# A change to a kernel

A Trainium2 kernel in raw Bass. Each change is traced through the code before it is run; then its result is given, and at the end why.

## The inputs

From the reference program:

~~~python
kernel_name = 'mk_xattn_seq_d2_seqx_r4_78b9ad'
~~~

The reference program's inputs, by name, type and shape:

~~~text
x: float32 [16, 128, 512]
ctx_2048: float32 [16, 128, 512]
L0_xattn_ln1_w: float32 [512]
L0_xattn_ln1_b: float32 [512]
L0_xattn_ln2_w: float32 [512]
L0_xattn_ln2_b: float32 [512]
L0_xattn_maa_x: float32 [512]
L0_xattn_maa_w1: float32 [512, 160]
L0_xattn_maa_w2: float32 [5, 32, 512]
L0_xattn_maa_stack: float32 [5, 512]
L0_xattn_time_decay: float32 [512]
L0_xattn_decay_w1: float32 [512, 64]
L0_xattn_decay_w2: float32 [64, 512]
L0_xattn_faaaa: float32 [32, 16]
L0_xattn_Wr: float32 [512, 512]
L0_xattn_Wk: float32 [512, 512]
L0_xattn_Wv: float32 [512, 512]
L0_xattn_Wg: float32 [512, 512]
L0_xattn_Wo: float32 [512, 512]
L0_xattn_gn_w: float32 [512]
L0_xattn_gn_b: float32 [512]
L0_xattn_ffn_maa_k: float32 [512]
L0_xattn_ffn_maa_r: float32 [512]
L0_xattn_ffn_Wk: float32 [512, 512]
L0_xattn_ffn_Wr: float32 [512, 512]
L0_xattn_ffn_Wv: float32 [512, 512]
L1_xattn_ln1_scale: float32 [512]
L1_xattn_ln1_offset: float32 [512]
L1_xattn_wq1: float32 [512, 2048]
L1_xattn_bq1: float32 [2048]
L1_xattn_wk1: float32 [512, 2048]
L1_xattn_bk1: float32 [2048]
L1_xattn_wv1: float32 [512, 2048]
L1_xattn_bv1: float32 [2048]
L1_xattn_wo1: float32 [2048, 512]
L1_xattn_bo1: float32 [512]
L1_xattn_bias_k1: float32 [1, 1, 16, 128]
L1_xattn_bias_v1: float32 [1, 1, 16, 128]
L1_xattn_ln2_scale: float32 [512]
L1_xattn_ln2_offset: float32 [512]
L1_xattn_wq2: float32 [512, 2048]
L1_xattn_bq2: float32 [2048]
L1_xattn_wk2: float32 [512, 2048]
L1_xattn_bk2: float32 [2048]
L1_xattn_wv2: float32 [512, 2048]
L1_xattn_bv2: float32 [2048]
L1_xattn_wo2: float32 [2048, 512]
L1_xattn_bo2: float32 [512]
L1_xattn_bias_k2: float32 [1, 1, 16, 128]
L1_xattn_bias_v2: float32 [1, 1, 16, 128]
L1_xattn_ln_mlp_scale: float32 [512]
L1_xattn_ln_mlp_offset: float32 [512]
L1_xattn_w_fc1: float32 [512, 2048]
L1_xattn_b_fc1: float32 [2048]
L1_xattn_w_fc2: float32 [2048, 512]
L1_xattn_b_fc2: float32 [512]
~~~

## The kernel

This version passes the check below. Parts that the changes do not touch are left out, as marked.

~~~python
from contextlib import ExitStack
import numpy as np
import concourse.bass as bass
from concourse import mybir
ALU = mybir.AluOpType
ACT = mybir.ActivationFunctionType
AX = mybir.AxisListType.X
F32 = mybir.dt.float32
FR = mybir.dt.float32r
P = 128
B, L, E = 16, 128, 512
EC = E // P
NQ = B // 4
QT = 4 * L
# ... lines 15 to 20 left out
VEC_NAMES = ["ln1_w", "ln1_b", "ln2_w", "ln2_b", "maa_x", "stack0", "stack1", "stack2", "stack3", "stack4",
             "time_decay", "faaaa", "gn_w", "gn_b", "ffn_maa_k", "ffn_maa_r",
             "s1", "o1", "s2", "o2", "s3", "o3"]
VEC = {n: i * EC for i, n in enumerate(VEC_NAMES)}
NV = len(VEC_NAMES) * EC
class Steps:
    def __init__(self, engine, sem, base=0):
        self.engine, self.sem, self.base, self.n = engine, sem, base, 0
    def link(self, instruction):
        self.n += 1
        instruction.then_inc(self.sem, 1)
        self.engine.wait_ge(self.sem, self.base + self.n)
def mm3(pe, out, lhs, rhs, first, last):
    pe.matmul(out, lhs[0], rhs[0], start=first, stop=False)
    pe.matmul(out, lhs[0], rhs[1], start=False, stop=False)
    return pe.matmul(out, lhs[1], rhs[0], start=False, stop=last)
# ... lines 37 to 42 left out
        ins = v.bn_aggr(mv[:, b, :], stats[:, b, :])
    ins.then_inc(stats_ready, 1)
def layernorm_dve(v, x4, xn4, stats, mv, std, rstd, bn_done, stats_ready, std_ready, xn0_ready, n, link):
    layernorm_stats(v, x4, stats, mv, rstd, bn_done, stats_ready, n)
    v.wait_ge(std_ready, n + 1)
    link(v.reciprocal(rstd[:, :], std[:, :]))
    for b in range(4):
        v.tensor_scalar(xn4[:, b, :], x4[:, b, :], mv[:, b, 0:1], rstd[:, b:b + 1], ALU.subtract,
                        ALU.mult).then_inc(xn0_ready, 1)
def time_mix(nc, io, x2):
# ... lines 53 to 55 left out
    with ExitStack() as ctx:
        def sb(n, s, d=F32):
            return ctx.enter_context(nc.sbuf_tensor("tm_" + n, s, d))
        def ps(n, s):
            return ctx.enter_context(nc.psum_tensor("tm_" + n, s, F32))
        def sem(n):
            return ctx.enter_context(nc.semaphore("tm_" + n))
        vec = sb("vec", [P, NV])
        ident = sb("ident", [P, P])
# ... lines 65 to 79 left out
        xq = sb("xq", [P, 4, E])
        stats = sb("stats", [P, 4, 6])
        mv = sb("mv", [P, 4, 2])
        std = sb("std", [P, 4])
        rstd = sb("rstd", [P, 4])
        s0 = sb("s0", [P, EC, HS, 4])
        xn = sb("xn", [P, EC, 4, L + 1])
        sx = sb("sx", [P, EC, QT])
        xf = sb("xf", [P, EC, QT])
        x_hi = sb("x_hi", [P, EC, QT], FR)
        x_lo = sb("x_lo", [P, EC, QT], FR)
# ... lines 91 to 102 left out
        const_in, small_in = sem("const_in"), sem("small_in")
        w_in, w_hi_ready, w_ready = [sem("w_in0"), sem("w_in1")], sem("w_hi_ready"), sem("w_ready")
        x_in, s0_in, res_in, x2_out, quad_done = sem("x_in"), sem("s0_in"), sem("res_in"), sem("x2_out"), sem("quad_done")
        bn_done = sem("bn_done")
        stats_ready, std_ready, xn0_ready = sem("stats_ready"), sem("std_ready"), sem("xn0_ready")
        xnT_full, xn_ready, prev_ready = sem("xnT_full"), sem("xn_ready"), sem("prev_ready")
        xf_ready, hi_ready, split_ready, x_used = sem("xf_ready"), sem("hi_ready"), sem("split_ready"), sem("x_used")
# ... lines 110 to 112 left out
        dve_step, v_hi_ready, v_split_ready = sem("dve_step"), sem("v_hi_ready"), sem("v_split_ready")
# ... lines 114 to 119 left out
        ready = sem("ready")
# ... lines 121 to 124 left out
        raw = [rr, gg]
# ... lines 126 to 128 left out
        DVE_STEPS = 1 + 4 + 8 + 3
# ... lines 130 to 145 left out
        def _(sp):
# ... lines 147 to 153 left out
            sp.dma_start(xq[:], io["x"][0:4].rearrange("b t e -> t b e")).then_inc(x_in, 16)
            for j in range(5):
                if j >= 2:
                    sp.wait_ge(w_ready, 2 + j - 1)
                sp.dma_start(raw[j % 2][:], io["l0w"][j]).then_inc(w_in[j % 2], 16)
            def quad(q, last):
                if not isinstance(q, int) or q > 0:
                    sp.wait_ge(scanned, q * (2 * HALVES))
                sp.dma_start(s0[:], io["s0"][bass.ds(q, 1)].rearrange("a p c d b -> (a p) c d b")).then_inc(s0_in, 16)
                if not last:
                    sp.wait_ge(xn0_ready, q * 4 + 4)
                    sp.dma_start(xq[:], io["x"][bass.ds(q * 4 + 4, 4)].rearrange("b t e -> t b e")).then_inc(x_in, 16)
                sp.wait_ge(acc_full, q * 4 + 4)
                sp.dma_start(sx[:], io["x"][bass.ds(q * 4, 4)].rearrange("b t e -> t b e")).then_inc(res_in, 16)
                sp.wait_ge(quad_done, q + 1)
                sp.dma_start(x2[bass.ds(q * 4, 4)].rearrange("b t e -> t b e"), sx[:]).then_inc(x2_out, 16)
# ... lines 170 to 173 left out
            sp.wait_ge(x2_out, NQ * 16 + 16)
        @block.gpsimd
        def _(gp):
            gp.memset(eps[:], EPS).then_inc(ready, 1)
            gp.memset(wd[:], 0.0).then_inc(ready, 1)
            gp.memset(kk[:, :, :, 0:1], 1.0).then_inc(ready, 1)
            gp.memset(vv[:, :, :, 0:1], 0.0).then_inc(ready, 1)
            gp.memset(h5e[0:1, 0:1], 0.0).then_inc(x2_out, 16)
            with gp.Fori(0, NQ) as q:
                for t in range(HALVES):
                    if t >= 4:
                        gp.wait_ge(rs_used, q * HALVES + (t - 3))
                    gp.wait_ge(scanned, q * (2 * HALVES) + 2 * (t + 1))
                    g = t // 8
                    gp.tensor_tensor(prod[t % 4], state[t % 2], rr[:, g:g + 1, :].broadcast_to([P, 2, QT]), ALU.mult).then_inc(rs_ready, 1)
        @block.scalar
        def _(act):
            act.wait_ge(small_in, 48)
            act.activation(spread_v[:].rearrange("p a b -> p (a b)"), raw_spread, ACT.Copy).then_inc(w_hi_ready, 1)
            act.activation(lora1[0][:], raw_lora1, ACT.Copy).then_inc(w_hi_ready, 1)
            act.activation(dec1[0][:], raw_dec1, ACT.Copy).then_inc(w_hi_ready, 1)
            for j in range(5):
                act.wait_ge(w_in[j % 2], 16 * (j // 2 + 1))
                act.activation(w_hi[:, j], raw[j % 2][:], ACT.Copy).then_inc(w_hi_ready, 1)
            act.wait_ge(ready, 4)
            act.wait_ge(const_in, N_CONST)
            act.wait_ge(w_ready, 7)
            with act.Fori(0, NQ) as q:
                def hi(j, c):
                    act.wait_ge(xf_ready, q * (4 * J) + (4 * j + c + 1))
                    if j > 0:
                        x_used_wait(act, q, j - 1, c)
                    act.activation(x_hi[:, c, :], xf[:, c, :], ACT.Copy).then_inc(hi_ready, 1)
                def decay(f):
# ... lines 208 to 211 left out
                    act.activation(ew[:], pj[(3 + f) % 2][:], ACT.Exp, bias=vec[:, col:col + 1]).then_inc(pj_free, 1)
                    act.wait_ge(pj_free, q * 7 + (3 + f + 1))
                    act.activation(wd[:, f, :, 1:L], quad3(ew[:])[:, :, 0:L - 1], ACT.Exp, scale=-1.0).then_inc(ew_ready, 1)
                def evacuate(j):
                    for f in range(EC):
# ... lines 217 to 219 left out
                        elif j == 3:
                            ins = act.activation(kk[:, f, :, 1:L + 1], quad3(vb[:, f, :]), ACT.Copy)
                        elif j == 4:
                            ins = act.activation(vv[:, f, :, 1:L + 1], quad3(vb[:, f, :]), ACT.Copy)
# ... lines 224 to 226 left out
                act.wait_ge(stats_ready, q + 1)
                act.activation(std[:, :], mv[:, :, 1], ACT.Sqrt, bias=eps[:]).then_inc(std_ready, 1)
                for c in range(EC):
                    act.wait_ge(xnT_full, q * 4 + (c + 1))
                    act.activation(xn[:, c, :, 1:L + 1], quad3(vb[:, c, :]), ACT.Identity,
                                   bias=vec[:, VEC["ln1_b"] + c:VEC["ln1_b"] + c + 1],
                                   scale=vec[:, VEC["ln1_w"] + c:VEC["ln1_w"] + c + 1]).then_inc(xn_ready, 1)
# ... lines 234 to 257 left out
                for c in range(EC):
                    act.activation(quad3(x_hi[:, c, :]), vv[:, c, :, 0:L], ACT.Copy).then_inc(v_hi_ready, 1)
                act.wait_ge(s0_in, q * 16 + 16)
                for t in range(HALVES):
                    act.wait_ge(vb_full, q * HALVES + (t + 1))
                    d = 2 * (t % 8)
                    act.activation(vb[:, 2 * (t % 2):2 * (t % 2) + 2, 0:QT:L], s0[:, t // 8, d:d + 2, :], ACT.Copy).then_inc(s0_set, 1)
                for c in range(EC):
                    act.wait_ge(cent_ready, q * 4 + (c + 1))
                    act.activation(quad3(xf[:, c, :]), vv[:, c, :, 1:L + 1], ACT.Square).then_inc(sq_ready, 1)
                act.wait_ge(var_full, q + 1)
                act.activation(ew[:], mx[0][:], ACT.Sqrt, bias=eps[:]).then_inc(gstd_ready, 1)
                for c in range(EC):
                    act.wait_ge(y_ready, q * 4 + (c + 1))
                    act.activation(x_hi[:, c, :], xf[:, c, :], ACT.Copy).then_inc(y_hi_ready, 1)
        @block.vector
        def _(v):
            v.wait_ge(w_hi_ready, 3)
            v.tensor_tensor(lora1[1][:], raw_lora1, lora1[0][:], ALU.subtract).then_inc(w_ready, 1)
            v.tensor_tensor(dec1[1][:], raw_dec1, dec1[0][:], ALU.subtract).then_inc(w_ready, 1)
            for j in range(5):
                v.wait_ge(w_hi_ready, 3 + j + 1)
                v.tensor_tensor(w_lo[:, j], raw[j % 2][:], w_hi[:, j], ALU.subtract).then_inc(w_ready, 1)
            v.wait_ge(ready, 4)
            v.wait_ge(const_in, N_CONST)
            v.wait_ge(w_ready, 7)
            with v.Fori(0, NQ) as q:
                steps = Steps(v, dve_step, q * DVE_STEPS)
                link = steps.link
                v.wait_ge(x_in, q * 16 + 16)
                layernorm_dve(v, xq, xf, stats, mv, std, rstd, bn_done, stats_ready, std_ready, xn0_ready, q, link)
                v.tensor_copy(xn[:, :, :, 0], prev[:, :, bass.ds(q * 4, 4)]).then_inc(prev_ready, 1)
                v.wait_ge(prev_ready, q + 1)
                v.wait_ge(x2_out, q * 16 + 16)
                for c in range(EC):
                    v.wait_ge(xn_ready, q * 4 + (c + 1))
                    link(v.tensor_tensor(quad3(sx[:, c, :]), xn[:, c, :, 0:L], xn[:, c, :, 1:L + 1], ALU.subtract))
                    if c == 0:
                        v.wait_ge(xnT_full, q * 4 + 4)
                    m = VEC["maa_x"] + c
                    v.scalar_tensor_tensor(out=quad3(xf[:, c, :]), in0=quad3(sx[:, c, :]), scalar=vec[:, m:m + 1],
                                           in1=xn[:, c, :, 1:L + 1], op0=ALU.mult, op1=ALU.add).then_inc(xf_ready, 1)
                def lo(j, c):
                    v.wait_ge(hi_ready, q * (4 * J) + (4 * j + c + 1))
                    v.tensor_tensor(x_lo[:, c, :], xf[:, c, :], x_hi[:, c, :], ALU.subtract).then_inc(split_ready, 1)
                for c in range(EC):
                    lo(0, c)
                for j in range(1, J):
                    for c in range(EC):
                        s = VEC["stack%d" % MIX[j]] + c
                        n = (j - 1) * 4 + c
                        v.wait_ge(split_ready, q * (4 * J) + (4 * (j - 1) + c + 1))
                        v.wait_ge(mx_full, q * 20 + (n + 1))
                        v.scalar_tensor_tensor(out=xf[:, c, :], in0=mx[n % 2][:], scalar=vec[:, s:s + 1],
                                               in1=sx[:, c, :], op0=ALU.add, op1=ALU.mult).then_inc(mx_free, 1)
# ... lines 313 to 315 left out
                        v.tensor_tensor(quad3(xf[:, c, :]), quad3(xf[:, c, :]), xn[:, c, :, 1:L + 1], ALU.add).then_inc(xf_ready, 1)
                    lo(j, EC - 1)
                v.wait_ge(f_free, q * 16 + 8)
                for c in range(EC):
                    u = VEC["faaaa"] + c
                    v.scalar_tensor_tensor(out=quad3(sx[:, c, :]), in0=quad3(rr[:, c, :]), scalar=vec[:, u:u + 1],
                                           in1=kk[:, c, :, 1:L + 1], op0=ALU.mult, op1=ALU.mult).then_inc(ruk_ready, 1)
                for c in range(EC):
                    v.wait_ge(v_hi_ready, q * 4 + (c + 1))
                    v.tensor_tensor(quad3(x_lo[:, c, :]), vv[:, c, :, 0:L], quad3(x_hi[:, c, :]), ALU.subtract).then_inc(v_split_ready, 1)
                v.wait_ge(v_split_ready, q * 4 + 4)
                for c in range(EC):
                    v.wait_ge(bonus_full, q * 4 + (c + 1))
                    v.tensor_tensor(vv[:, c, :, 1:L + 1], quad3(pj[c % 2][:]), vv[:, c, :, 1:L + 1], ALU.mult).then_inc(bonus_used, 1)
                v.wait_ge(bonus_used, q * 4 + 4)
                def add_bonus(g):
                    v.wait_ge(acc_full, q * 4 + (g + 1))
                    v.tensor_tensor(vv[:, g, :, 1:L + 1], quad3(mx[g % 2][:]), vv[:, g, :, 1:L + 1], ALU.add).then_inc(att_ready, 1)
                for t in range(HALVES):
# ... lines 335 to 338 left out
                    v.tensor_tensor(pair4, pair4, kk[:, g:g + 1, :, 0:L].broadcast_to([P, 2, 4, L]), ALU.mult).then_inc(kv_ready, 1)
# ... lines 340 to 342 left out
                    for d in range(2):
                        v.tensor_tensor_scan(state[t % 2][:, d, :], wd[:, g].rearrange("p b t -> p (b t)"), pair[:, d, :], 0.0,
                                             ALU.mult, ALU.add).then_inc(scanned, 1)
# ... lines 346 to 349 left out
                for c in range(EC):
                    v.wait_ge(mean_full, q * 4 + (c + 1))
                    v.tensor_tensor(vv[:, c, :, 1:L + 1], vv[:, c, :, 1:L + 1], quad3(pj[c % 2][:]), ALU.subtract).then_inc(cent_ready, 1)
                v.wait_ge(gstd_ready, q + 1)
                v.reciprocal(ew[:], ew[:]).then_inc(grstd_ready, 1)
                for c in range(EC):
                    v.wait_ge(unpacked, q * 4 + (c + 1))
                    link(v.tensor_tensor(quad3(xf[:, c, :]), vv[:, c, :, 1:L + 1], quad3(vb[:, c, :]), ALU.mult))
                    w, b_ = VEC["gn_w"] + c, VEC["gn_b"] + c
                    link(v.tensor_scalar(xf[:, c, :], xf[:, c, :], vec[:, w:w + 1], vec[:, b_:b_ + 1], ALU.mult, ALU.add))
                    v.tensor_tensor(xf[:, c, :], xf[:, c, :], gg[:, c, :], ALU.mult).then_inc(y_ready, 1)
                    if c > 0:
                        v.wait_ge(y_hi_ready, q * 4 + c)
                        v.tensor_tensor(x_lo[:, c - 1, :], xf[:, c - 1, :], x_hi[:, c - 1, :], ALU.subtract).then_inc(y_split_ready, 1)
                v.wait_ge(y_hi_ready, q * 4 + EC)
                v.tensor_tensor(x_lo[:, EC - 1, :], xf[:, EC - 1, :], x_hi[:, EC - 1, :], ALU.subtract).then_inc(y_split_ready, 1)
                v.wait_ge(res_in, q * 16 + 16)
                for b in range(4):
                    v.wait_ge(wo_full, q * 4 + (b + 1))
                    ins = v.tensor_tensor(sx[:, b, :], sx[:, b, :], wo_bank[b][:], ALU.add)
                    if b < 3:
                        link(ins)
                ins.then_inc(quad_done, 1)
                assert steps.n == DVE_STEPS
        @block.tensor
        def _(pe):
            pe.wait_ge(const_in, N_CONST)
            pe.wait_ge(w_ready, 7)
            with pe.Fori(0, NQ) as q:
                def mix(j, c):
                    if j >= J:
                        return
                    m, n = MIX[j], (j - 1) * 4 + c
                    if n >= 2:
                        pe.wait_ge(mx_free, q * 20 + (n - 1))
                    if m < 4:
                        lhs, rhs = lora2[32 * m:32 * m + 32, c * P:(c + 1) * P], h5[32 * m:32 * m + 32, :]
                    else:
                        lhs, rhs = lora2e[:, c * P:(c + 1) * P], h5e[:]
                    pe.matmul(mx[n % 2][:], lhs, rhs, start=True, stop=True).then_inc(mx_full, 1)
                def stage(j, c):
                    pe.wait_ge(split_ready, q * (4 * J) + (4 * j + c + 1))
                    x = (x_hi[:, c, :], x_lo[:, c, :])
                    first, last = c == 0, c == EC - 1
                    if j == 0:
                        for k, rows in ((0, P), (1, LORA)):
                            ins = mm3(pe, pj[k][0:rows, :], [t[:, c, k * P:k * P + rows] for t in lora1], x, first, last)
                            if last:
                                ins.then_inc(pj_full, 1)
                    elif j == 1:
                        if first:
                            pe.wait_ge(pj_free, q * 7 + 1)
                        ins = mm3(pe, pj[0][0:64, :], [t[:, c, :] for t in dec1], x, first, last)
                        if last:
                            ins.then_inc(pj_full, 1)
                    else:
                        for f in range(EC):
                            if first and j > 2:
                                pe.wait_ge(f_free, q * 16 + ((j - 3) * 4 + f + 1))
                            ins = mm3(pe, vb[:, f, :], [t[:, j - 2, c, f * P:(f + 1) * P] for t in (w_hi, w_lo)], x, first, last)
# ... lines 410 to 416 left out
                for b in range(4):
                    pe.wait_ge(xn0_ready, q * 4 + (b + 1))
                    for c in range(EC):
                        ins = pe.transpose(vb[:, c, b * P:(b + 1) * P], xf[:, b, c * P:(c + 1) * P], ident[:])
                        if b == 3:
                            ins.then_inc(xnT_full, 1)
# ... lines 423 to 425 left out
                for c in range(EC):
                    mix(1, c)
                for j in range(1, J):
# ... lines 429 to 432 left out
                    mix(j + 1, 0)
                    mix(j + 1, 1)
# ... lines 435 to 437 left out
                    mix(j + 1, 2)
# ... lines 439 to 441 left out
                    mix(j + 1, 3)
# ... lines 443 to 446 left out
                for c in range(EC):
# ... lines 448 to 452 left out
                    pe.matmul(pj[c % 2][:], head_sum[:], sx[:, c, :], start=True, stop=True).then_inc(bonus_full, 1)
                def spread(t):
# ... lines 455 to 460 left out
                    for e in range(2):
                        d = 2 * (t % 8) + e
                        pe.matmul(vb[:, 2 * (t % 2) + e, :], spread_v[:, d, :], x_hi[:, g, :], start=True, stop=False)
                        ins = pe.matmul(vb[:, 2 * (t % 2) + e, :], spread_v[:, d, :], x_lo[:, g, :], start=False, stop=True)
# ... lines 465 to 472 left out
                        ins = pe.matmul(mx[g % 2][:], pick_k[:, HS - 1 - d:HS - 1 - d + P], prod[t % 4][:, e, :], start=d == 0, stop=d == 15)
                    ins.then_inc(rs_used, 1)
                    if t % 8 == 7:
                        pe.wait_ge(rs_used, q * HALVES + (t + 1))
                        pe.nop().then_inc(acc_full, 1)
                pe.wait_ge(f_free, q * 16 + 16)
                spread(0)
                spread(1)
                for t in range(HALVES):
                    spread(t + 2)
                    if t >= 1:
                        accumulate(t - 1)
                accumulate(HALVES - 1)
                for c in range(EC):
                    pe.wait_ge(att_ready, q * 4 + (c + 1))
                    if c >= 2:
                        pe.wait_ge(cent_ready, q * 4 + (c - 1))
                    pe.matmul(pj[c % 2][:], head_mean[:], vv[:, c, :, 1:L + 1], start=True, stop=True).then_inc(mean_full, 1)
                for c in range(EC):
                    pe.wait_ge(sq_ready, q * 4 + (c + 1))
                    ins = pe.matmul(mx[0][32 * c:32 * c + 32, :], head_mean4[:], xf[:, c, :], start=True, stop=True)
                ins.then_inc(var_full, 1)
                pe.wait_ge(grstd_ready, q + 1)
                for c in range(EC):
                    pe.matmul(vb[:, c, :], unpack[:, c, :], ew[:], start=True, stop=True).then_inc(unpacked, 1)
                for c in range(EC):
                    pe.wait_ge(y_split_ready, q * 4 + (c + 1))
                    for b in range(4):
                        ins = mm3(pe, wo_bank[b][:], (x_hi[:, c, b * P:(b + 1) * P], x_lo[:, c, b * P:(b + 1) * P]),
                                  (w_hi[:, 4, c, :], w_lo[:, 4, c, :]), c == 0, c == EC - 1)
                        if c == EC - 1:
                            ins.then_inc(wo_full, 1)
def channel_mix(nc, io, x2, x3):
    with ExitStack() as ctx:
        def sb(n, s, d=F32):
            return ctx.enter_context(nc.sbuf_tensor("cm_" + n, s, d))
        def ps(n, s):
            return ctx.enter_context(nc.psum_tensor("cm_" + n, s, F32))
        def sem(n):
            return ctx.enter_context(nc.semaphore("cm_" + n))
        vec = sb("vec", [P, NV])
        ident = sb("ident", [P, P])
        prev = sb("prev", [P, EC, B])
        eps = sb("eps", [P, 1])
# ... lines 517 to 557 stand in the diff
            gp.memset(eps[:], EPS).then_inc(ready, 1)
# ... lines 559 to 667 stand in the diff
    RING = 2
    STAGE = 6 * 16 + 4 * 16 + HT + 2
    HALF = 2 * STAGE + 4 * 16
    KW = L + 2
    BANK_TR, BANK_SC, BANK_PV, BANK_BV = 2, 4, 6, 7
    LN_BANKS = (2, 3, 6, 7)
    ORDER = (0, 1, 2, 3, 4, 5)
    ORDER_FIRST = (1, 3, 4, 5, 0, 2)
    HV = {"bq": 0, "bk": 1, "bv": 2, "bias_k": 3, "bias_v": 4}
    with ExitStack() as ctx:
        def sb(n, s, d=F32):
            return ctx.enter_context(nc.sbuf_tensor("ca_" + n, s, d))
        def two(n, s):
            return (sb(n + "_hi", s, FR), sb(n + "_lo", s, FR))
        def sem(n):
            return ctx.enter_context(nc.semaphore("ca_" + n))
        vec = sb("vec", [P, NV])
        hv = sb("hv", [P, 11 * NH])
        ident = sb("ident", [P, P])
        eps = sb("eps", [P, 1])
        bo = sb("bo", [P, 3, E])
        bias_k = two("bias_k", [P, 2 * NH])
        c2 = two("ctx", [P, EC, HT * L])
        h2 = two("h", [P, EC, HT * L])
        xres = sb("xres", [P, HT, E])
        lt = sb("lt", [P, 4, E])
        lh = sb("lh", [P, EC, QT])
        stats = sb("stats", [P, 4, 6])
        mv = sb("mv", [P, 4, 2])
        std = sb("std", [P, 4])
        rstd = sb("rstd", [P, 4])
        sq, sk, sv = sb("sq", [P, EC, 256]), sb("sk", [P, EC, 256]), sb("sv", [P, EC, 256])
        so = sb("so", [P, 2, E])
        gelu = sk[:].rearrange("p (k a) m -> p k (a m)", k=2)
        wq, wk, wv = two("wq", [P, EC, 256]), two("wk", [P, EC, 256]), two("wv", [P, EC, 256])
        wo = two("wo", [P, 2, E])
        qT = [two("q%d" % i, [P, QT]) for i in range(2)]
        kT = [two("k%d" % i, [P, 4, KW]) for i in range(2)]
        vT = two("v", [P, 4, 256])
        pr = [sb("pr%d" % i, [P, 4, KW]) for i in range(2)]
        pT = [two("pt%d" % i, [P, QT]) for i in range(2)]
        cT = [two("ct%d" % i, [P, QT]) for i in range(2)]
# ... lines 710 to 716 left out
        bvs = sb("bvs", [NH, E])
        pbT = sb("pbT", [NH, HT * L])
        ps = ctx.enter_context(nc.psum_tensor("ca_ps", [P, 8, QT], F32))
        const_in, ready, bk_hi, bk_split = sem("const_in"), sem("ready"), sem("bk_hi"), sem("bk_split")
        x_in, c_in, out_done = [[sem("%s%d" % (n, quad)) for quad in range(2)] for n in ("x_in", "c_in", "out_done")]
# ... lines 722 to 725 left out
        bn_done, stats_ready, std_ready, xn0_ready = sem("bn_done"), sem("stats_ready"), sem("std_ready"), sem("xn0_ready")
        ln_step, lnT_full, lh_ready, h_hi, h_split = sem("ln_step"), sem("lnT_full"), sem("lh_ready"), sem("h_hi"), sem("h_split")
# ... lines 728 to 752 left out
        def attention_slots(engine, h, st, first_slot, slot, last_slot):
            first_slot(Slot(h, st, 0, 0, attn=False))
            slot(Slot(h, st, 0, 1))
            with engine.Fori(1, G) as g:
# ... lines 757 to 768 left out
        def mlp_slots(engine, h, slot, second_norm, next_ctx):
# ... lines 770 to 773 left out
            with engine.Fori(1, G) as g:
# ... lines 775 to 780 left out
        def head_col(st, kind, g, hd):
            return hv[:, bass.ds(g * 2 + ((st * 5 + HV[kind]) * NH + hd), 1)]
        block = ctx.enter_context(nc.Block())
        @block.sync
        def _(sp):
            for tile, name in ((vec, "vec"), (ident, "ident"), (hv, "head_vec"), (bo, "bo")):
                sp.dma_start(tile[:], io[name]).then_inc(const_in, 16)
# ... lines 788 to 790 left out
            for quad, tile in ((0, lh), (1, lt)):
                sp.dma_start(tile[:], io["ctxT"][:, :, quad * QT:(quad + 1) * QT]).then_inc(c_in[quad], 16)
            with sp.Fori(0, 2) as h:
                for quad in range(2):
                    sp.wait_ge(out_done[quad], h * 16 + 16)
                    sp.dma_start(xres[:, quad * 4:quad * 4 + 4, :],
                                 x3[bass.ds(h * HT + quad * 4, 4)].rearrange("b t e -> t b e")).then_inc(x_in[quad], 16)
                for st in range(2):
                    with sp.Fori(0, G) as g:
                        gq, gk = h * 24 + (st * 8 + g), h * 16 + (st * 8 + g)
                        sp.wait_ge(wv_split, gk + 1)
                        sp.dma_start(sv[:], io["wv"][bass.ds(g + (st * 8 + 1), 1)].rearrange("a p c m -> (a p) c m")).then_inc(wv_in, 16)
                        sp.wait_ge(wo_split, gq + 1)
                        sp.dma_start(so[:], io["wo"][bass.ds(g + st * 8, 1)].rearrange("a p c m -> (a p) c m")).then_inc(wo_in, 16)
                        sp.wait_ge(wq_split, (gq + 1) * 2)
                        sp.dma_start(sq[:], io["wq"][bass.ds(g + (st * 8 + 1), 1)].rearrange("a p c m -> (a p) c m")).then_inc(wq_in, 16)
                        sp.wait_ge(wk_split, gk + 1)
                        sp.dma_start(sk[:], io["wk"][bass.ds(g + (st * 8 + 1), 1)].rearrange("a p c m -> (a p) c m")).then_inc(wk_in, 16)
                def mlp_weights(g):
                    gq = h * 24 + (16 + g)
                    sp.wait_ge(wo_split, gq + 1)
                    sp.dma_start(so[:], io["wo"][bass.ds(g + 16, 1)].rearrange("a p c m -> (a p) c m")).then_inc(wo_in, 16)
                    sp.wait_ge(wq_split, (gq + 1) * 2)
                    sp.dma_start(sq[:], io["wq"][bass.ds(g + 17, 1)].rearrange("a p c m -> (a p) c m")).then_inc(wq_in, 16)
                def other_ctx(quad):
                    sp.dma_start(lh[:], io["ctxT"][:, :, bass.ds(h * (-HT * L) + (HT * L + quad * QT), QT)]).then_inc(c_in[quad], 16)
# ... lines 817 to 822 left out
                with sp.Fori(2, G) as g:
                    mlp_weights(g)
                for quad in range(2):
                    sp.wait_ge(evacuated, h * HALF + (HALF + RING - 4 * (1 - quad)))
                    sp.dma_start(out[bass.ds(h * HT + quad * 4, 4)].rearrange("b t e -> t b e"),
                                 xres[:, quad * 4:quad * 4 + 4, :]).then_inc(out_done[quad], 16)
# ... lines 829 to 831 left out
        def _(gp):
            gp.memset(eps[:], EPS).then_inc(ready, 1)
            gp.memset(dbias[:], 0.0).then_inc(ready, 1)
            for hd in range(2):
                gp.memset(kT[hd][0][:, :, L + 1:KW].bitcast(F32), 0.0).then_inc(ready, 1)
                gp.memset(kT[hd][1][:, :, L + 1:KW].bitcast(F32), 0.0).then_inc(ready, 1)
            for s, n in ((out_done[0], 16), (out_done[1], 16), (wo_split, 1), (evacuated, RING), (exp_done, 1),
                         (ct_split, 1), (tr_full, 2)):
                gp.memset(pb[0:1, 0, 0:1], 0.0).then_inc(s, n)
                gp.drain()
            gp.wait_ge(const_in, 64)
            with gp.Fori(0, 2) as h:
                for st in range(3):
                    for quad in range(2):
                        gp.wait_ge(xn0_ready, (h * 3 + st) * 8 + (quad * 4 + 4))
                        for b in range(quad * 4, quad * 4 + 4):
                            ins = gp.tensor_tensor(xres[:, b, :], xres[:, b, :], bo[:, st, :], ALU.add)
                        ins.then_inc(bo_added, 1)
        @block.scalar
        def _(act):
            def split_q(gq, k):
                act.wait_ge(wq_in, (gq + 1) * 16)
                act.activation(wq[0][:, :, k * P:(k + 1) * P], sq[:, :, k * P:(k + 1) * P], ACT.Copy).then_inc(wq_hi, 1)
            def split_one(w, raw, w_in, w_hi, g):
                act.wait_ge(w_in, (g + 1) * 16)
                act.activation(w[0][:], raw[:], ACT.Copy).then_inc(w_hi, 1)
            def project_hi(S, i):
# ... lines 859 to 861 left out
                if k >= 4:
                    act.activation(vT[0][:, (k - 4) * 2:(k - 4) * 2 + 2, :].rearrange("p b m -> p (b m)"), src, ACT.Copy).then_inc(p_hi, 1)
# ... lines 864 to 879 left out
            def probs_hi(S, hd):
                act.wait_ge(tr_full, S.n * 2 + (hd - 1 + 2))
                act.activation(pT[hd][0][:], ps[:, BANK_TR + hd, :], ACT.Copy).then_inc(pt_hi, 1)
# ... lines 883 to 886 left out
            def roots(j, quad):
                act.wait_ge(stats_ready, j * 2 + (quad + 1))
                act.activation(std[:, :], mv[:, :, 1], ACT.Sqrt, bias=eps[:]).then_inc(std_ready, 1)
            def h_his(st, j, quad):
# ... lines 891 to 893 left out
                for c in (2, 3):
                    w, b_ = VEC["s%d" % (st + 1)] + c, VEC["o%d" % (st + 1)] + c
                    act.activation(lh[:, c, :], ps[:, LN_BANKS[c], :], ACT.Identity, bias=vec[:, b_:b_ + 1],
                                   scale=vec[:, w:w + 1]).then_inc(lh_act, 1)
                for c in range(EC):
# ... lines 899 to 902 left out
                    act.activation(h2[0][:, c, quad * QT:(quad + 1) * QT], lh[:, c, :], ACT.Copy).then_inc(h_hi, 1)
            def ctx_hi(quad, tile, n):
                act.wait_ge(c_in[quad], n * 16 + 16)
                act.activation(c2[0][:, :, quad * QT:(quad + 1) * QT], tile[:], ACT.Copy).then_inc(c_hi, 1)
            def first_slot(S):
# ... lines 908 to 913 left out
                if S.st > 0:
                    roots(j, 1)
                project_hi(S, 2)
                project_hi(S, 3)
                if S.st == 0:
                    roots(j, 0)
                    roots(j, 1)
# ... lines 921 to 924 left out
            def last_slot(S):
                act.wait_ge(ring_full, S.ring)
                exps(S, 0)
                act.activation(bvs[:], ps[0:NH, BANK_BV, :], ACT.Copy).then_inc(bvs_ready, 1)
# ... lines 929 to 931 left out
                roots(S.h * 3 + (S.st + 1), 0)
# ... lines 933 to 958 left out
            def mlp_slot(S):
# ... lines 960 to 963 left out
                if S.proj:
                    for k in range(2):
# ... lines 966 to 968 left out
                        act.activation(gelu[:, k, :], ps[:, BANK_SC + k, :], ACT.Gelu,
                                       bias=hv[:, bass.ds(S.g * 2 + (10 * NH + k), 1)]).then_inc(gelu_ready, 1)
# ... lines 971 to 973 left out
                        act.activation(S.u[k][0][:], gelu[:, k, :], ACT.Copy).then_inc(u_hi, 1)
            act.wait_ge(const_in, 64)
            act.activation(bias_k[0][:].rearrange("p (s h) -> p s h", s=2),
                           hv[:, 0:10 * NH].rearrange("p (s k h) -> p s k h", s=2, k=5)[:, :, HV["bias_k"], :], ACT.Copy).then_inc(bk_hi, 1)
            act.wait_ge(ready, 6)
# ... lines 979 to 990 left out
        def _(v):
            def split_q(gq, k):
                v.wait_ge(wq_hi, gq * 2 + (k + 1))
                v.tensor_tensor(wq[1][:, :, k * P:(k + 1) * P], sq[:, :, k * P:(k + 1) * P], wq[0][:, :, k * P:(k + 1) * P],
                                ALU.subtract).then_inc(wq_split, 1)
            def split_one(w, raw, w_hi, w_split, g):
                v.wait_ge(w_hi, g + 1)
                v.tensor_tensor(w[1][:], raw[:], w[0][:], ALU.subtract).then_inc(w_split, 1)
            def add_output(idx, b, bank):
                v.wait_ge(ring_full, idx + 1)
                v.tensor_tensor(xres[:, b, :], xres[:, b, :], ps[:, bank, :], ALU.add).then_inc(evacuated, 1)
            def project_lo(S, i):
# ... lines 1003 to 1005 left out
                if k >= 4:
                    tiles = [t[:, (k - 4) * 2:(k - 4) * 2 + 2, :].rearrange("p b m -> p (b m)") for t in vT]
                    v.tensor_tensor(tiles[1], src, tiles[0], ALU.subtract).then_inc(evacuated, 1)
                    return
                hd = k // 2
                if k % 2 == 0:
                    v.scalar_tensor_tensor(out=qT[hd][1][:], in0=src, scalar=head_col(S.st, "bq", S.g, hd),
                                           in1=qT[hd][0][:], op0=ALU.add, op1=ALU.subtract).then_inc(evacuated, 1)
                else:
# ... lines 1015 to 1018 left out
                    v.scalar_tensor_tensor(out=kT[hd][1][:, :, 0:L], in0=src.rearrange("p (b t) -> p b t", b=4),
                                           scalar=head_col(S.st, "bk", S.g, hd), in1=kT[hd][0][:, :, 0:L],
                                           op0=ALU.add, op1=ALU.subtract).then_inc(evacuated, 1)
# ... lines 1022 to 1230 left out
            def transpose(S, hd):
                pe.wait_ge(norm_done, S.n * 2 + (hd - 1))
                for b in range(4):
                    ins = pe.transpose(ps[:, BANK_TR + hd, b * L:(b + 1) * L], pr[hd][:, b, 0:L], ident[:])
                ins.then_inc(tr_full, 1)
# ... lines 1236 to 1350 left out
def build(nc, io, out):
    x2 = nc.dram_tensor("x2_dram", (B, L, E), F32, kind="Internal").ap()
    time_mix(nc, io, x2)
    x3 = nc.dram_tensor("x3_dram", (B, L, E), F32, kind="Internal").ap()
# ... lines 1355 to 1418 left out
~~~

## The check

Each version is built for the chip and then run in the instruction-level simulator with its race detector on. The run must end, and the outputs must be finite and agree with the reference within bounds. A version can fail by a data race, a semaphore race, a deadlock, NaN or inf, wrong values, a read of memory that it has not written, or a refusal by the build. The simulator fills memory that was never written with NaN and refuses most reads of bytes that still belong to an earlier tile.

## Change 1, to the kernel above

~~~diff
--- before.py
+++ after.py
@@ -517,41 +517,52 @@
         w_hi = sb("w_hi", [P, 3, EC, E], FR)
         w_lo = sb("w_lo", [P, 3, EC, E], FR)
         xq = sb("xq", [P, 4, E])
+        xres = sb("xres", [P, 4, E])
         stats = sb("stats", [P, 4, 6])
         mv = sb("mv", [P, 4, 2])
         std = sb("std", [P, 4])
         rstd = sb("rstd", [P, 4])
+        lnx = sb("lnx", [P, 4, E])
         xn = sb("xn", [P, EC, 4, L + 1])
         sx = sb("sx", [P, EC, QT])
         xf = [sb("xk", [P, EC, QT]), sb("xr", [P, EC, QT])]
         x_hi = [sb("xk_hi", [P, EC, QT], FR), sb("xr_hi", [P, EC, QT], FR)]
         x_lo = [sb("xk_lo", [P, EC, QT], FR), sb("xr_lo", [P, EC, QT], FR)]
+        relu = sb("relu", [P, EC, QT])
+        k2_hi = sb("k2_hi", [P, EC, QT], FR)
+        k2_lo = sb("k2_lo", [P, EC, QT], FR)
         gate = sb("gate", [P, 4, E])
+        gy = sb("gy", [P, 4, E])
         tr = ps("tr", [P, 4, QT])
         mm = ps("mm", [P, 4, QT])
         const_in, w_in, w_hi_ready, w_ready = sem("const_in"), [sem("w_in%d" % j) for j in range(3)], sem("w_hi_ready"), sem("w_ready")
-        x_in, x3_out, quad_done, ready = sem("x_in"), sem("x3_out"), sem("quad_done"), sem("ready")
+        x_in, res_in, x3_out, added, ready = sem("x_in"), sem("res_in"), sem("x3_out"), sem("added"), sem("ready")
         bn_done, stats_ready, std_ready, xn0_ready = sem("bn_done"), sem("stats_ready"), sem("std_ready"), sem("xn0_ready")
-        xnT_full, xn_ready, prev_ready = sem("xnT_full"), sem("xn_ready"), sem("prev_ready")
-        xf_ready, hi_ready, split_ready = sem("xf_ready"), sem("hi_ready"), sem("split_ready")
-        k_full, r_full, y_full = sem("k_full"), sem("r_full"), sem("y_full")
+        ln_step, xnT_full, xn_ready, prev_ready = sem("ln_step"), sem("xnT_full"), sem("xn_ready"), sem("prev_ready")
+        sx_ready, xf_ready, hi_ready, split_ready = sem("sx_ready"), sem("xf_ready"), sem("hi_ready"), sem("split_ready")
+        k_full, r_full, y_full, relu_ready = sem("k_full"), sem("r_full"), sem("y_full"), sem("relu_ready")
         k2_ready, k2_hi_ready, k2_split_ready = sem("k2_ready"), sem("k2_hi_ready"), sem("k2_split_ready")
-        gate_ready, gated, dve_step = sem("gate_ready"), sem("gated"), sem("dve_step")
-        DVE_STEPS = 1 + 4 + 4 + 3
+        gate_ready, gated = sem("gate_ready"), sem("gated")
+        raw = [gate, relu, gy]
         block = ctx.enter_context(nc.Block())
         @block.sync
         def _(sp):
-            raw = [gate, xf[0], xf[1]]
+            sp.dma_start(xq[:], x2[0:4].rearrange("b t e -> t b e")).then_inc(x_in, 16)
             for tile, name in ((vec, "vec"), (ident, "ident"), (prev, "prev0")):
                 sp.dma_start(tile[:], io[name]).then_inc(const_in, 16)
             for j in range(3):
                 sp.dma_start(raw[j][:], io["l0w"][5 + j]).then_inc(w_in[j], 16)
-            with sp.Fori(0, NQ) as q:
-                sp.wait_ge(quad_done, q + 1)
+            def load_and_store(q, more):
+                if more:
+                    sp.wait_ge(xn0_ready, q * 4 + 4)
+                    sp.dma_start(xq[:], x2[bass.ds(q * 4 + 4, 4)].rearrange("b t e -> t b e")).then_inc(x_in, 16)
                 sp.wait_ge(x3_out, q * 16 + 16)
-                sp.dma_start(xq[:], x2[bass.ds(q * 4, 4)].rearrange("b t e -> t b e")).then_inc(x_in, 16)
-                sp.wait_ge(quad_done, q + 2)
-                sp.dma_start(x3[bass.ds(q * 4, 4)].rearrange("b t e -> t b e"), xq[:]).then_inc(x3_out, 16)
+                sp.dma_start(xres[:], x2[bass.ds(q * 4, 4)].rearrange("b t e -> t b e")).then_inc(res_in, 16)
+                sp.wait_ge(added, q * 4 + 4)
+                sp.dma_start(x3[bass.ds(q * 4, 4)].rearrange("b t e -> t b e"), xres[:]).then_inc(x3_out, 16)
+            with sp.Fori(0, NQ - 1) as q:
+                load_and_store(q, True)
+            load_and_store(NQ - 1, False)
             sp.wait_ge(x3_out, NQ * 16 + 16)
         @block.gpsimd
         def _(gp):
@@ -559,109 +570,166 @@
             gp.memset(sx[0:1, 0, 0:1], 0.0).then_inc(x3_out, 16)
         @block.scalar
         def _(act):
-            raw = [gate, xf[0], xf[1]]
-            for j in range(3):
+            def split_w(j):
                 act.wait_ge(w_in[j], 16)
                 act.activation(w_hi[:, j], raw[j][:], ACT.Copy).then_inc(w_hi_ready, 1)
-            act.wait_ge(const_in, 48)
-            act.wait_ge(ready, 1)
-            act.wait_ge(w_ready, 3)
-            with act.Fori(0, NQ) as q:
+            def roots(q):
                 act.wait_ge(stats_ready, q + 1)
                 act.activation(std[:, :], mv[:, :, 1], ACT.Sqrt, bias=eps[:]).then_inc(std_ready, 1)
+            def normalised(q):
                 act.wait_ge(xnT_full, q + 1)
                 for c in range(EC):
                     act.activation(xn[:, c, :, 1:L + 1], tr[:, c, :].rearrange("p (b t) -> p b t", b=4), ACT.Identity,
                                    bias=vec[:, VEC["ln2_b"] + c:VEC["ln2_b"] + c + 1],
                                    scale=vec[:, VEC["ln2_w"] + c:VEC["ln2_w"] + c + 1]).then_inc(xn_ready, 1)
-                for j in range(2):
-                    for c in range(EC):
-                        act.wait_ge(xf_ready, q * 8 + 4 * j + c + 1)
-                        act.activation(x_hi[j][:, c, :], xf[j][:, c, :], ACT.Copy).then_inc(hi_ready, 1)
-                for c in range(EC):
-                    act.wait_ge(k2_ready, q * 4 + c + 1)
-                    act.activation(x_hi[0][:, c, :], xf[0][:, c, :], ACT.Copy).then_inc(k2_hi_ready, 1)
-                for b in range(4):
-                    act.wait_ge(r_full, q * 4 + b + 1)
+            def mix_hi(q, j):
+                for c in range(EC):
+                    act.wait_ge(xf_ready, q * 8 + (4 * j + c + 1))
+                    act.activation(x_hi[j][:, c, :], xf[j][:, c, :], ACT.Copy).then_inc(hi_ready, 1)
+            def square(q):
+                for c in range(EC):
+                    act.wait_ge(k_full, q * 4 + (c + 1))
+                    act.activation(relu[:, c, :], mm[:, c, :], ACT.Relu).then_inc(relu_ready, 1)
+                for c in range(EC):
+                    act.wait_ge(k2_ready, q * 4 + (c + 1))
+                    act.activation(k2_hi[:, c, :], xf[0][:, c, :], ACT.Copy).then_inc(k2_hi_ready, 1)
+            def gates(q):
+                for b in range(4):
+                    act.wait_ge(r_full, q * 4 + (b + 1))
                     act.activation(gate[:, b, :], tr[:, b, :], ACT.Sigmoid).then_inc(gate_ready, 1)
+            split_w(0)
+            act.wait_ge(ready, 1)
+            roots(0)
+            act.wait_ge(const_in, 48)
+            normalised(0)
+            mix_hi(0, 0)
+            split_w(1)
+            mix_hi(0, 1)
+            split_w(2)
+            act.wait_ge(w_ready, 3)
+            with act.Fori(0, NQ - 1) as q:
+                roots(q + 1)
+                square(q)
+                normalised(q + 1)
+                mix_hi(q + 1, 0)
+                gates(q)
+                mix_hi(q + 1, 1)
+            square(NQ - 1)
+            gates(NQ - 1)
         @block.vector
         def _(v):
-            raw = [gate, xf[0], xf[1]]
-            v.memset(std[:], 1.0).then_inc(quad_done, 1)
-            for j in range(3):
+            def split_w(j):
                 v.wait_ge(w_hi_ready, j + 1)
                 v.tensor_tensor(w_lo[:, j], raw[j][:], w_hi[:, j], ALU.subtract).then_inc(w_ready, 1)
-            v.wait_ge(const_in, 48)
-            v.wait_ge(w_ready, 3)
-            with v.Fori(0, NQ) as q:
-                steps = Steps(v, dve_step, q * DVE_STEPS)
-                link = steps.link
+            def link(q):
+                def step(ins):
+                    ins.then_inc(ln_step, 1)
+                    v.wait_ge(ln_step, q + 1)
+                return step
+            def norm(q):
                 v.wait_ge(x_in, q * 16 + 16)
-                layernorm_dve(v, xq, xf[0], stats, mv, std, rstd, bn_done, stats_ready, std_ready, xn0_ready, q, link)
+                layernorm_dve(v, xq, lnx, stats, mv, std, rstd, bn_done, stats_ready, std_ready, xn0_ready, q, link(q))
+            def shift(q):
                 v.tensor_copy(xn[:, :, :, 0], prev[:, :, bass.ds(q * 4, 4)]).then_inc(prev_ready, 1)
                 v.wait_ge(prev_ready, q + 1)
                 for c in range(EC):
-                    v.wait_ge(xn_ready, q * 4 + c + 1)
-                    link(v.tensor_tensor(sx[:, c, :].rearrange("p (b t) -> p b t", b=4), xn[:, c, :, 0:L],
-                                         xn[:, c, :, 1:L + 1], ALU.subtract))
-                for j, name in ((0, "ffn_maa_k"), (1, "ffn_maa_r")):
-                    for c in range(EC):
-                        if j == 0 and c == 0:
-                            v.wait_ge(xnT_full, q + 1)
-                        m = VEC[name] + c
-                        v.scalar_tensor_tensor(out=xf[j][:, c, :].rearrange("p (b t) -> p b t", b=4),
-                                               in0=sx[:, c, :].rearrange("p (b t) -> p b t", b=4), scalar=vec[:, m:m + 1],
-                                               in1=xn[:, c, :, 1:L + 1], op0=ALU.mult, op1=ALU.add).then_inc(xf_ready, 1)
-                    for c in range(EC):
-                        v.wait_ge(hi_ready, q * 8 + 4 * j + c + 1)
-                        v.tensor_tensor(x_lo[j][:, c, :], xf[j][:, c, :], x_hi[j][:, c, :], ALU.subtract).then_inc(split_ready, 1)
-                v.wait_ge(k_full, q * 4 + 4)
-                for c in range(EC):
-                    link(v.tensor_copy(sx[:, c, :], mm[:, c, :]))
-                    v.scalar_tensor_tensor(out=xf[0][:, c, :], in0=mm[:, c, :], scalar=0.0, in1=sx[:, c, :],
-                                           op0=ALU.max, op1=ALU.mult).then_inc(k2_ready, 1)
-                for c in range(EC):
-                    v.wait_ge(k2_hi_ready, q * 4 + c + 1)
-                    v.tensor_tensor(x_lo[0][:, c, :], xf[0][:, c, :], x_hi[0][:, c, :], ALU.subtract).then_inc(k2_split_ready, 1)
-                for b in range(4):
-                    v.wait_ge(gate_ready, q * 4 + b + 1)
-                    v.wait_ge(y_full, q * 4 + b + 1)
-                    v.tensor_tensor(sx[:, b, :], gate[:, b, :], mm[:, b, :], ALU.mult).then_inc(gated, 1)
-                    v.wait_ge(gated, q * 4 + b + 1)
-                    ins = v.tensor_tensor(xq[:, b, :], xq[:, b, :], sx[:, b, :], ALU.add)
-                    if b < 3:
-                        link(ins)
-                ins.then_inc(quad_done, 1)
-                assert steps.n == DVE_STEPS
+                    v.wait_ge(xn_ready, q * 4 + (c + 1))
+                    v.tensor_tensor(sx[:, c, :].rearrange("p (b t) -> p b t", b=4), xn[:, c, :, 0:L],
+                                    xn[:, c, :, 1:L + 1], ALU.subtract).then_inc(sx_ready, 1)
+            def mix(q, j, name):
+                for c in range(EC):
+                    v.wait_ge(sx_ready, q * 4 + (c + 1))
+                    m = VEC[name] + c
+                    v.scalar_tensor_tensor(out=xf[j][:, c, :].rearrange("p (b t) -> p b t", b=4),
+                                           in0=sx[:, c, :].rearrange("p (b t) -> p b t", b=4), scalar=vec[:, m:m + 1],
+                                           in1=xn[:, c, :, 1:L + 1], op0=ALU.mult, op1=ALU.add).then_inc(xf_ready, 1)
+                for c in range(EC):
+                    v.wait_ge(hi_ready, q * 8 + (4 * j + c + 1))
+                    v.tensor_tensor(x_lo[j][:, c, :], xf[j][:, c, :], x_hi[j][:, c, :], ALU.subtract).then_inc(split_ready, 1)
+            def square(q):
+                for c in range(EC):
+                    v.wait_ge(relu_ready, q * 4 + (c + 1))
+                    v.tensor_tensor(xf[0][:, c, :], relu[:, c, :], relu[:, c, :], ALU.mult).then_inc(k2_ready, 1)
+                for c in range(EC):
+                    v.wait_ge(k2_hi_ready, q * 4 + (c + 1))
+                    v.tensor_tensor(k2_lo[:, c, :], xf[0][:, c, :], k2_hi[:, c, :], ALU.subtract).then_inc(k2_split_ready, 1)
+            def add(q):
+                v.wait_ge(res_in, q * 16 + 16)
+                for b in range(4):
+                    v.wait_ge(gate_ready, q * 4 + (b + 1))
+                    v.wait_ge(y_full, q * 4 + (b + 1))
+                    v.tensor_tensor(gy[:, b, :], gate[:, b, :], mm[:, b, :], ALU.mult).then_inc(gated, 1)
+                    v.wait_ge(gated, q * 4 + (b + 1))
+                    v.tensor_tensor(xres[:, b, :], xres[:, b, :], gy[:, b, :], ALU.add).then_inc(added, 1)
+            v.memset(std[:], 1.0)
+            norm(0)
+            split_w(0)
+            v.wait_ge(const_in, 48)
+            shift(0)
+            mix(0, 0, "ffn_maa_k")
+            split_w(1)
+            mix(0, 1, "ffn_maa_r")
+            split_w(2)
+            with v.Fori(0, NQ - 1) as q:
+                v.wait_ge(xnT_full, q + 1)
+                norm(q + 1)
+                square(q)
+                shift(q + 1)
+                v.wait_ge(k2_split_ready, q * 4 + 4)
+                mix(q + 1, 0, "ffn_maa_k")
+                v.wait_ge(gate_ready, q * 4 + 4)
+                mix(q + 1, 1, "ffn_maa_r")
+                add(q)
+            square(NQ - 1)
+            add(NQ - 1)
         @block.tensor
         def _(pe):
-            pe.wait_ge(const_in, 48)
-            pe.wait_ge(w_ready, 3)
-            with pe.Fori(0, NQ) as q:
-                for b in range(4):
-                    pe.wait_ge(xn0_ready, q * 4 + b + 1)
+            def transpose(q):
+                for b in range(4):
+                    pe.wait_ge(xn0_ready, q * 4 + (b + 1))
                     for c in range(EC):
-                        ins = pe.transpose(tr[:, c, b * P:(b + 1) * P], xf[0][:, b, c * P:(c + 1) * P], ident[:])
+                        ins = pe.transpose(tr[:, c, b * P:(b + 1) * P], lnx[:, b, c * P:(c + 1) * P], ident[:])
                 ins.then_inc(xnT_full, 1)
+            def keys(q):
                 for f in range(EC):
                     for c in range(EC):
-                        pe.wait_ge(split_ready, q * 8 + c + 1)
+                        pe.wait_ge(split_ready, q * 8 + (c + 1))
                         ins = mm3(pe, mm[:, f, :], (w_hi[:, 0, c, f * P:(f + 1) * P], w_lo[:, 0, c, f * P:(f + 1) * P]),
                                   (x_hi[0][:, c, :], x_lo[0][:, c, :]), c == 0, c == EC - 1)
                     ins.then_inc(k_full, 1)
-                pe.wait_ge(xn_ready, q * 4 + 4)
-                for b in range(4):
+            def receptances(q, busy):
+                for b in range(4):
+                    if busy:
+                        pe.wait_ge(xn_ready, q * 4 + (4 + b + 1))
                     for c in range(EC):
-                        pe.wait_ge(split_ready, q * 8 + 4 + c + 1)
+                        pe.wait_ge(split_ready, q * 8 + (4 + c + 1))
                         ins = mm3(pe, tr[:, b, :], (x_hi[1][:, c, b * P:(b + 1) * P], x_lo[1][:, c, b * P:(b + 1) * P]),
                                   (w_hi[:, 1, c, :], w_lo[:, 1, c, :]), c == 0, c == EC - 1)
                     ins.then_inc(r_full, 1)
+            def values(q):
                 for b in range(4):
                     for c in range(EC):
                         pe.wait_ge(k2_split_ready, q * 4 + (c + 1 if b == 0 else 4))
-                        ins = mm3(pe, mm[:, b, :], (x_hi[0][:, c, b * P:(b + 1) * P], x_lo[0][:, c, b * P:(b + 1) * P]),
+                        ins = mm3(pe, mm[:, b, :], (k2_hi[:, c, b * P:(b + 1) * P], k2_lo[:, c, b * P:(b + 1) * P]),
                                   (w_hi[:, 2, c, :], w_lo[:, 2, c, :]), c == 0, c == EC - 1)
                     ins.then_inc(y_full, 1)
+            pe.wait_ge(const_in, 48)
+            transpose(0)
+            pe.wait_ge(xn_ready, 4)
+            pe.wait_ge(w_ready, 1)
+            with pe.Fori(0, NQ - 1) as q:
+                pe.wait_ge(added, q * 4)
+                keys(q)
+                pe.wait_ge(gate_ready, q * 4)
+                transpose(q + 1)
+                pe.wait_ge(w_ready, 2)
+                receptances(q, True)
+                pe.wait_ge(w_ready, 3)
+                values(q)
+            pe.wait_ge(added, NQ * 4 - 4)
+            keys(NQ - 1)
+            receptances(NQ - 1, False)
+            values(NQ - 1)
 def cross_attend(nc, io, x3, out):
     HT = 8
     G = NH // 2
~~~

### Trace

1. The diff, in order.
- Buffers: adds `xres`, `lnx`, `relu`, `k2_hi`, `k2_lo`, `gy`. `raw` becomes `[gate, relu, gy]`.
- Semaphores: adds `res_in`, `added`, `ln_step`, `sx_ready`, `relu_ready`. Drops `quad_done` and `dve_step`.
- Sync: the first `xq` load is issued at once. The next quad is prefetched after `xn0_ready`, and the residual goes through `xres` after `x3_out`.
- GpSimd: unchanged (`eps` memset, then `sx[0:1, 0, 0:1]` memset with `x3_out` +16).
- Scalar: prologue, then a loop of NQ-1 = 3 trips, then a tail. It adds a Relu from `mm` to `relu`.
- Vector: the same pipelining. The `std` memset loses its increment, and the x2_out-like gate through sync is gone.
- Tensor: transposes read `lnx`, `receptances` gets per-bank waits, `values` reads `k2_hi`/`k2_lo`.

2. Space. There are fifteen 8192-byte tiles (xq, xres, lnx, sx, xf×2, x_hi×2, x_lo×2, relu, k2_hi, k2_lo, gate, gy) = 122880. `w_hi` and `w_lo` give 49152, `xn` 8256, and the small ones about 1300. The sum is about 181600 bytes, well under the roughly 208 KiB the Trainium skill's SBUF page calls usable. PSUM is 4 + 4 banks, unchanged.

3. Prefetch counts. `xq` trip 0: the prologue load brings `x_in` to 16 and `norm(0)` waits 16. `load_and_store(0, True)` waits `xn0_ready` 4, by which point `norm(0)` has read `xq`, then brings `x_in` to 32. `norm(1)` waits 32. At q=2 the load is rows 12..15 and `x_in` reaches 64; `norm(3)` waits 64. Only one increment is in flight on `x_in` at a time. `xres`: the store finishes (`x3_out`) before the next load, and `add(q)` waits `res_in` q*16+16. Closed.

4. `v.memset(std[:], 1.0)` has no increment. Can it race with `roots(0)` writing `std`? Scalar waits `stats_ready` 1, set by a later Vector instruction. The Trainium skill gives the Vector queue as strict FIFO, and `ins.then_inc(stats_ready, 1)` on the last `bn_aggr` already stands for the earlier ones in that queue. No fault is seen here.

5. `lnx`: `norm(q+1)` rewrites it after `v.wait_ge(xnT_full, q + 1)`, which follows the last transpose of quad q. `ln_step`: one link per norm, values 1..4, waits q+1. Closed.

6. PSUM `tr`. `transpose(q+1)` waits `gate_ready` q*4, so the sigmoids of q-1 have read all banks; at q=0 the wait is 0 and only `normalised(0)` has read, covered by `xn_ready` 4. `receptances(q, True)` bank b waits `xn_ready` q*4+4+b+1, so bank 0 at q=0 waits 5, the Identity of bank 0 for quad 1. The tail `receptances(3, False)` needs the `tr` reads of `gates(2)`. `pe.wait_ge(added, 12)` implies them, since `add(2)` waits `gate_ready` 12. Closed.

7. PSUM `mm`. `keys(q)` waits `added` q*4, so `gy` has read the banks. `values(q)` waits `k2_split_ready`, which Vector reaches only after all four `relu_ready` waits, so Scalar has read every bank. Closed.

8. SBUF reuse across quads.
- `x_hi[0]`, `x_lo[0]`: rewritten after `square(q)`, whose waits rest on `k_full` q*4+4.
- `xf[0]`: `mix(q+1, 0)` waits `k2_split_ready` q*4+4, so Scalar's `k2_hi` copies are over.
- `x_hi[1]`, `x_lo[1]`: Scalar passes `r_full` in `gates(q)`, and Vector waits `gate_ready` q*4+4.
- `k2_hi`: rewritten after `k_full` of q+1, which Tensor issues after `values(q)`; matmuls complete in order.
- `xn`: `normalised(q+1)` needs `xnT_full` q+2, hence `xn0_ready` of q+1, issued by Vector after `mix(q, 1)`.
- `gate`, `relu`, `gy` as raw weights: Scalar waits `w_ready` 3 before the loop, and Vector first writes `gy` in `add(0)` after its wait for `gate_ready` 1, which Scalar raises after that wait.
Closed.

9. Deadlock on trip 0. Vector: `xnT_full` 1, `norm(1)` (Scalar `roots(1)` answers), `square(0)` (Tensor `keys(0)`, Scalar Relu), `shift(1)` (Scalar `normalised(1)` after Tensor `transpose(1)`), `mix(1, 0)`, `gate_ready` 4 (Scalar `gates(0)` after `receptances(0)`), `mix(1, 1)`, `add(0)`. Scalar visits the same points in the same order. Trips 1 and 2 shift the counts only. The tail asks for nothing from a fifth quad. No cycle.

10. The GpSimd seed of `x3_out`. The line is `gp.memset(sx[0:1, 0, 0:1], 0.0).then_inc(x3_out, 16)`, a real write to partition 0, element 0 of `sx`. Who else writes those bytes first? `shift(0)` on Vector: `v.tensor_tensor(sx[:, c, :]..., ALU.subtract).then_inc(sx_ready, 1)` at c=0, covering them. What orders the two?
- Before the change: sync did `sp.wait_ge(x3_out, q * 16 + 16)` before the load into `xq`, and Vector waited `x_in` before everything. That chained the memset ahead of every `sx` write.
- After: the first load has no wait in front of it, so `x_in` 16 says nothing about `x3_out`.

11. Every other wait Vector meets before that write: `x_in` 16, `bn_done`, `std_ready` 1, `w_hi_ready` 1, `const_in` 48, `prev_ready` 1, `xn_ready` 1. Behind them Scalar waits `w_in[0]`, `ready` 1, `stats_ready`, `const_in`, `xnT_full`; Tensor waits `const_in`, `xn0_ready`. `ready` 1 comes from `gp.memset(eps[:], EPS)`, which stands before the `sx` memset, so it covers only the earlier instruction. `x3_out` is waited on only by sync, first in `load_and_store(0)` after the prefetch. It reaches Vector through `res_in` in `add(0)`, after `shift(0)` and even `shift(1)` have written `sx`, and after `mix(0, 0)` has read it.

12. So the GpSimd write of `sx[0, 0, 0]` is unordered with Vector's write of it and with the read in `mix(0, 0)`. Time probably separates them by microseconds, so values would come out right, but no semaphore does. By contrast, time_mix has `v.wait_ge(x2_out, q * 16 + 16)` directly on Vector before its own later work.

13. Weighing. Counts, banks, space and progress close in steps 2 to 9. The unordered pair of step 11 exists on every schedule and sits in the first quad, so a detector based on semaphore order should report it as a data race on `sx` between GpSimd and Vector. The remaining doubt is whether the detector flags accesses far apart in time.

Verdict before the run: it fails with a data race (chance of passing: 14 in 100).

### Result

The version failed with a data race.

~~~text
RaceCondition: Single-core race (core 0)
WRITE(cm_sx) without proper synchronization with prior op WRITE(cm_sx) which is Pool instruction #143, but this WRITE is only synchronized with Pool instructions through #142.
Prior Instruction I-2570 :  PL Memset out=[dt.float32@cm_sx_set:[[2048, 1], [1, 1]]] mode=Const constant=0  update:S[cm_x3_out]+=16
Current Instruction I-2742 : DVE TensorTensor wait:S[cm_xn_ready]>=1 out=[dt.float32@cm_sx_set:[[2048, 128], [1, 512]]] in=[dt.float32@cm_xn_set:[[2064, 128], [129, 4], [1, 128]], dt.float32@cm_xn_set+1:[[2064, 128], [129, 4], [1, 128]]] op=AluOpType.subtract  update:S[cm_sx_ready]++1
~~~

## Trying a fix

Steps 10 to 12 found it. Pool #143 is I-2570, the `cm_sx` memset adding 16 to `cm_x3_out`; #142 is likely the `eps` memset. I-2742 is the subtraction in `shift(0)`. Vector needs its own wait for `x3_out` 16 before that write.

~~~diff
--- before.py
+++ after.py
@@ -666,4 +666,5 @@
             split_w(0)
             v.wait_ge(const_in, 48)
+            v.wait_ge(x3_out, 16)
             shift(0)
             mix(0, 0, "ffn_maa_k")
~~~

The wait puts the memset before the first write of `sx` and so before the reads in `mix(0, 0)`. GpSimd waits for nothing before its increment, so no deadlock arises. The next increment of `x3_out` is the first store's, which follows `added` 4 and hence this wait, so the count is safe. Space is unchanged. The remaining risk is a later fault that the early stop hid in the pipelined loop or its tail. Chance of passing: 88 in 100.

The patched version passed the check.

The pass bears out the cause and shows no later fault hidden in the pipelined loop or its tail; the patched version was not run on a chip. The patch cures the fault, since Vector itself now waits for the seed before it writes `sx`. It keeps the whole change and gives up only the freedom to start `shift(0)` before the seed. A seeding memset on bytes that nothing else uses would be another place to mend.

## Why change 1 failed

The rule is that where two engines access the same bytes and at least one of them writes, the later access must be ordered by a semaphore wait, its own or one reached through a chain of waits, that covers the completion of the earlier. The Trainium skill's architecture overview agrees: the engines run in parallel and synchronise only through semaphores. Before the change, sync waited for `x3_out` 16 ahead of the `xq` load, and Vector waited for `x_in` 16 ahead of its first `sx` write.

On a chip nothing orders the pair in the failing version, so a late memset could zero one element of `sx`. It is issued very early, so damage is possible but improbable (not run).

The trace in hindsight. The forecast of the trace was right, and step 11 decided it by separating the completion that `ready` 1 covers from the one that `x3_out` carries.

One side remark in step 10 is false: "Vector waited `x_in` before everything". In the old code the `std` memset and three `w_lo` subtractions came before that wait. It did precede every `sx` write, which is all the argument needs. Step 11's list of "every other wait" also misses `ln_step` 1, which `norm(0)` waits on after its reciprocal. Vector raises that semaphore itself, so it carries no Pool completion and the argument stands.

The result settles step 13's doubt for this pair: the detector does flag it. Step 4 leans on `layernorm_stats`, whose lines are mostly left out. The failing run stopped too early to test steps 5 to 9; the patched version ran to the end with the detector on, and its pass agrees with them.

To carry over. When a prologue load is moved ahead of a wait, check whether that wait also ordered a seeding memset that writes a live buffer. Trace the seed's own increment to the first access of those bytes, a read or a write, by each other engine, since an increment on the instruction before it does not cover it.
